# A change to a kernel

A Trainium2 kernel in raw Bass. Each change is traced through the code before it is run; then its result is given, and at the end why.

## The inputs

From the reference program:

~~~python
kernel_name = 'mk_gnn_resnorm_d4_gnn_r8_716dd4'
~~~

The reference program's inputs, by name, type and shape:

~~~text
x: float32 [6250, 64]
src: int32 [200000]
dst: int32 [200000]
edge_attr_128: float32 [200000, 128]
edge_attr_16: float32 [200000, 16]
edge_attr_64: float32 [200000, 64]
L0_gnn_W: float32 [64, 64]
L0_gnn_b: float32 [64]
L1_gnn_W1: float32 [64, 64]
L1_gnn_b1: float32 [64]
L1_gnn_W2: float32 [64, 64]
L1_gnn_b2: float32 [64]
L2_gnn_fc_w: float32 [128, 256]
L2_gnn_fc_b: float32 [128]
L2_gnn_bn1_w: float32 [128]
L2_gnn_bn1_b: float32 [128]
L2_gnn_bn2_w: float32 [64]
L2_gnn_bn2_b: float32 [64]
L3_gnn_We: float32 [2, 16, 64]
L3_gnn_be: float32 [2, 64]
L3_gnn_Wpre: float32 [2, 128, 64]
L3_gnn_bpre: float32 [2, 64]
L3_gnn_Wpost: float32 [2, 448, 64]
L3_gnn_bpost: float32 [2, 64]
L3_gnn_Wlin: float32 [2, 64, 64]
L3_gnn_blin: float32 [2, 64]
L3_gnn_gamma: float32 [2, 64]
L3_gnn_beta: float32 [2, 64]
~~~

## The kernel

This version passes the check below. Parts that the changes do not touch are left out, as marked.

~~~python
import concourse.bass as bass
from concourse import mybir
from contextlib import ExitStack
N, E, F = 6250, 200000, 64
P = 128
NT = -(-N // P)
NP = NT * P
LAST = N - (NT - 1) * P
J = 4
BLK = P * J
U = 4
NB = -(-(-(-(E // 2) // BLK)) // U) * U
H = NB * BLK
IT = NB // U
BASE1 = E - H
OVER = H - BASE1
BIG = 3e38
SOFT, GCN1, GCN2, STAT, MSG, PNA1, PNA2 = range(7)
GATHER = (SOFT, GCN1, GCN2, STAT, PNA1, PNA2)
SCANS = (SOFT, GCN1, GCN2, MSG, PNA1, PNA2)
PNA = (PNA1, PNA2)
UNITS = {SOFT: 3, GCN1: 1, GCN2: 1, MSG: 1, PNA1: 3, PNA2: 3}
GS = 4
GROUPS = [(a, min(a + GS, NT)) for a in range(0, NT, GS)]
NG = len(GROUPS)
class Ring:
    def __init__(self, sem, name, adds):
        self.sems = [sem(f"{name}{u}") for u in range(U)]
        self.adds, self.base, total = adds, {}, 0
        for p in range(7):
            self.base[p] = total
            total += adds.get(p, 0) * IT
    def done(self, engine, p, i, u, back=0):
        own = u >= back
        value = i * self.adds[p] + (self.base[p] + self.adds[p] * own)
        if not (isinstance(value, int) and value <= 0):
            engine.wait_ge(self.sems[u - back if own else u - back + U], value)
    def all_done(self, engine, p):
        for u in range(U):
            engine.wait_ge(self.sems[u], self.base[p] + IT * self.adds[p])
def gnn_kernel(nc, x, src, dst, ea128, ea16, ea64, W0, b0, W1, b1, W2, b2, fcw, fcb, bn1w, bn1b,
               bn2w, bn2b, We, be, Wpre, bpre, Wpost, bpost, Wlin, blin, gamma, beta, out):
    f32, bf16, i32, u16 = mybir.dt.float32, mybir.dt.bfloat16, mybir.dt.int32, mybir.dt.uint16
    ALU, ACT, AX = mybir.AluOpType, mybir.ActivationFunctionType, mybir.AxisListType
    dram = lambda name, shape, dt=f32: nc.dram_tensor(name, shape, dt, kind="Internal").ap()
    keep_d = dram("keep_d", (2, H), bf16)
    table_d = [dram(f"table_d{p}", (NP, F)) for p in range(4)]
    tsrc_d, tdst_d = dram("tsrc_d", (NP, 2 * F)), dram("tdst_d", (NP, 2 * F))
    runs1_d, runs3_d = dram("runs1_d", (2 * H, F)), dram("runs3_d", (2 * H, 3 * F))
    seed_d = dram("seed_d", (2 * H, 2 * F))
    total_d = dram("total_d", (NB, P, 2, BLK))
    ctx = ExitStack()
    with ctx:
        sb = lambda name, shape, dt=f32: ctx.enter_context(nc.sbuf_tensor(name, shape, dt))
        pb = lambda name, shape, dt=f32: ctx.enter_context(nc.psum_tensor(name, shape, dt))
        sem = lambda name: ctx.enter_context(nc.semaphore(name))
        ident, onesN = sb("ident", [P, P]), sb("onesN", [P, P])
        tri, ones = sb("tri", [P, P]), sb("ones", [P, P])
        valid = sb("valid", [P, 1])
        src_all = sb("src_all", [P, 2, NB, J], u16)
        dlo, dhi = sb("dlo", [P, 2, NB, J], bf16), sb("dhi", [P, 2, NB, J], bf16)
        iota = sb("iota", [P, P], bf16)
        idx_src = sb("idx_src", [P, U, 2 * J], i32)
        mid_i, mid_row = sb("mid_i", [2, 1], i32), sb("mid_row", [2, 2 * F])
        arena = sb("arena", [P, 2 * U * 2 * BLK])
        gat = arena[:, 0:U * 2 * BLK].rearrange("p (u j h c) -> p u j h c", u=U, j=J, h=2)
        seed = arena[:, U * 2 * BLK:2 * U * 2 * BLK].rearrange("p (u h j c) -> p u h j c", u=U, j=J, h=2)
        zbuf = arena[:, 0:U * 2 * BLK].rearrange("p (u n) -> p u n", u=U)
        ebuf = arena[:, U * 2 * BLK:2 * U * 2 * BLK].rearrange("p (u n) -> p u n", u=U)
        gat1 = arena[:, :].rearrange("p (u m) -> p u m", u=U)[:, :, 0:2 * J * F]
        attr = sb("attr", [P, 2, 2 * J * P])
        keep = sb("keep", [P, 2, 2 * BLK], bf16)
        neg, pos = sb("neg", [P, 2, 2 * BLK], bf16), sb("pos", [P, 2, 2 * BLK], bf16)
        res = sb("res", [P, 2, 3, BLK + 1])
        dif, expd = sb("dif", [P, 2, 2 * BLK]), sb("expd", [P, 2, 2 * BLK])
        eT = dif
        msg = dif[:, :, :].rearrange("p a (b n) -> p (a b) n", n=BLK)
        mex = sb("mex", [P, BLK])
        hot_lo = pos[:, :, :].rearrange("p s (n c) -> p s n c", c=P)
        hot_hi = sb("hot_hi", [P, 2, 2 * J, NT], bf16)
        obuf = sb("obuf", [P, 2, 2 * J * 3 * F])
        obuf_f = obuf[:, :, :].rearrange("p s n -> p (s n)")
        feat = sb("feat", [P, NT, 4 * F])
        xres, tab = sb("xres", [P, NT, F]), sb("tab", [P, NT, F])
        tmp, tmp2 = (arena[:, n * NT * F:(n + 1) * NT * F].rearrange("p (w c) -> p w c", c=F) for n in range(2))
        row0 = sb("row0", [P, 3 * F])
        cnt, pre, endf, flag, full, dinv, amp, mu, var = (
            sb(n, [P, NT]) for n in ("cnt", "pre", "endf", "flag", "full", "dinv", "amp", "mu", "var"))
        endi, starti = sb("endi", [P, NT], i32), sb("starti", [P, NT], i32)
        deglo, deghi = sb("deglo", [P, NT]), sb("deghi", [P, NT])
        aT = expd
        stats = feat[:, :, :].rearrange("p w c -> p (w c)")[:, 0:2 * NB * 6].rearrange("p (n k) -> p n k", k=6)
        agg2 = sb("agg2", [P, 2])
        bnsc, bnbi = sb("bnsc", [P, 2]), sb("bnbi", [P, 2])
        nrow = sb("nrow", [P, 4, F])
        col1 = sb("col1", [P, 4])
        w0T = sb("w0T", [F, F])
        w1s, w2s = sb("w1s", [F, F]), sb("w2s", [F, F])
        wdT, wsT, weT = sb("wdT", [F, P]), sb("wsT", [F, P]), sb("weT", [P, P])
        wtop, wbot = sb("wtop", [F, 2, F]), sb("wbot", [F, 2, F])
        weS, weST = sb("weS", [16, 2, F]), sb("weST", [F, 2, 16])
        cS = sb("cS", [16, 2, F])
        wblk = sb("wblk", [P, 2, J, P])
        wpost = obuf_f[:, 0:512].rearrange("p (l n c) -> p l n c", l=2, n=4)
        wpostT = obuf_f[0:F, 512:1536].rearrange("p (l n c) -> p l n c", l=2, n=4)
        wlin = sb("wlin", [F, 2, F])
        wcomb = sb("wcomb", [P, 2, 2, 2 * F])
        vecs = sb("vecs", [F, 2, 2])
        vecb = obuf_f[0:F, 1536:2048].rearrange("p (l n c) -> p l n c", l=2, n=2)
        fcraw, wraw0 = obuf_f[:, 2048:2304], obuf_f[0:F, 2304:2304 + F]
        B = {n: sb("B" + n, [P, k * F]) for n, k in (
            ("b0", 1), ("b1", 1), ("b2", 1), ("fcb", 2), ("bn2w", 1), ("bn2b", 1), ("bpre", 2),
            ("blin", 2), ("gamma", 2), ("beta", 2))}
        bnw_c, bnb_c = sb("bnw_c", [P, 2]), sb("bnb_c", [P, 2])
        pm = pb("pm", [P, 2, BLK])
        pt = pb("pt", [P, 3, BLK])
        pe_ = pb("pe_", [P, 2, BLK])
        ph = pb("ph", [P, BLK])
        one = lambda ps, k=1: {p: k for p in ps}
        ring = lambda name, adds: Ring(sem, name, adds)
        s_idx = ring("s_idx", one(GATHER))
        s_gat = ring("s_gat", one(GATHER, 2 * J * 16))
        s_att = ring("s_att", {SOFT: 32, STAT: 32, MSG: 64, PNA1: 32, PNA2: 32})
        s_kee = ring("s_kee", one((*SCANS, STAT), 32))
        s_neg = ring("s_neg", one((SOFT, *PNA)))
        s_eT = ring("s_eT", one((STAT, *PNA)))
        s_eC = ring("s_eC", one((STAT, *PNA)))
        s_col = ring("s_col", one(GATHER))
        s_zero_out = ring("s_zero_out", one((GCN1, GCN2), 16))
        s_sed = ring("s_sed", one((STAT,), 32))
        s_seT = ring("s_seT", one((STAT,)))
        s_cus = ring("s_cus", one(GATHER))
        s_hot = ring("s_hot", one((SOFT,)))
        s_hus = ring("s_hus", one((SOFT,)))
        s_dif = ring("s_dif", one((SOFT,)))
        s_exp = ring("s_exp", one((SOFT,)))
        s_abs = ring("s_abs", one((MSG,)))
        s_e1 = ring("s_e1", one((MSG,)))
        s_ln = ring("s_ln", one((MSG,)))
        s_sp = ring("s_sp", one((MSG,)))
        s_sg = ring("s_sg", one((MSG,)))
        s_res = ring("s_res", one((*SCANS, STAT)))
        s_row = ring("s_row", one(SCANS))
        s_rev = ring("s_rev", one(SCANS))
        s_out = ring("s_out", one((*SCANS, STAT), 16))
        s_lk = ring("s_lk", {SOFT: 3, MSG: 3, **one((GCN1, GCN2, STAT, *PNA), 0)})
        s_c, s_ld, s_w, s_wp, s_wc, s_wd = (sem(n) for n in ("s_c", "s_ld", "s_w", "s_wp", "s_wc", "s_wd"))
        s_kw, s_kd, s_dve, s_pre, s_zero = (sem(n) for n in ("s_kw", "s_kd", "s_dve", "s_pre", "s_zero"))
        s_h, s_cum, s_cnt, s_end, s_endg, s_r0, s_free = (sem(n) for n in (
            "s_h", "s_cum", "s_cnt", "s_end", "s_endg", "s_r0", "s_free"))
# ... lines 151 to 158 left out
        def feats(w, c):
            return feat[:, w, c * P:(c + 1) * P]
        ENDS = (SOFT, GCN1, GCN2, MSG, PNA1, PNA2)
        CALLS = [
# ... lines 163 to 168 left out
            (feats, P, 2, lambda c: wcomb[:, 0, c, :], 2 * F),
            (lambda w, c: feat[:, w, 0:F], F, 1, lambda c: wtop[:, 1, :], F),
            (feats, P, 2, lambda c: wcomb[:, 1, c, :], 2 * F),
        ]
        STEPS = [(k, g, c) for k, call in enumerate(CALLS) for g in range(NG) for c in range(call[2])]
        first_step = {k: next(n for n, s in enumerate(STEPS) if s[0] == k) for k in range(len(CALLS))}
        calls_before = {SOFT: 0, GCN1: 2, GCN2: 3, STAT: 5, MSG: 5, PNA1: 6, PNA2: 8}
        LOADED = 16 * (4 + 2 * 10 + 6 + 4 + 8 + 2)
        TABLE = {GCN1: 16, GCN2: 32, STAT: 64, PNA1: 80, PNA2: 96}
        SKIP = OVER % BLK
        assert OVER // BLK == 1
        wide = feat[:, :, :].rearrange("p w c -> p (w c)").bitcast(i32)
        EW = 2 * H // P
        cur_i, prev_i, src_i, dst_i, lo_i, hi_i = (wide[:, n * EW:(n + 1) * EW] for n in range(6))
        as_blocks = lambda a: a.rearrange("p (h b j) -> p h b j", h=2, j=J)
        flat = lambda a: a[:, :, :, :].rearrange("p h b j -> p (h b j)")
        keep_w = hot_lo[:, :, :, :].rearrange("p s n c -> p (s n c)")[:, 0:EW]
        blk = lambda i, u: i * U + u
        @block.sync
        def _(sp):
            nload = 0
            def load(o, i):
                nonlocal nload
                sp.dma_start(o, i).then_inc(s_ld, 16)
                nload += 1
            for h, e0 in ((0, 0), (1, BASE1)):
                for to, of in ((dst_i, dst), (src_i, src)):
                    sp.dma_start(as_blocks(to)[:, h, :, :], of[e0:e0 + H].rearrange("(b p j) -> p b j", p=P, j=J))\
                      .then_inc(s_pre, 16)
            half = H // P
# ... lines 199 to 216 left out
                load(vecs[:, l, 0:1], be[l, :].rearrange("(c a) -> c a", a=1))
                load(vecs[:, l, 1:2], bpost[l, :].rearrange("(c a) -> c a", a=1))
            for n, v in (("b0", b0), ("b1", b1), ("b2", b2), ("fcb", fcb), ("bn2w", bn2w), ("bn2b", bn2b)):
                load(B[n][:, :], v.rearrange("(a c) -> a c", a=1).broadcast_to([P, v.shape[0]]))
            for n, v in (("bpre", bpre), ("blin", blin), ("gamma", gamma), ("beta", beta)):
                load(B[n][:, :], v.rearrange("(a l) c -> a (l c)", a=1).broadcast_to([P, 2 * F]))
            for part in range(2):
                for h in range(2):
                    at = slice(h * F, h * F + F)
                    load(bnw_c[at, part:part + 1], bn1w[part * F:part * F + F].rearrange("(c a) -> c a", a=1))
                    load(bnb_c[at, part:part + 1], bn1b[part * F:part * F + F].rearrange("(c a) -> c a", a=1))
            sp.wait_ge(s_zero, 1)
            load(xres[:, 0:NT - 1, :], x[0:(NT - 1) * P, :].rearrange("(w p) c -> p w c", p=P))
            load(xres[0:LAST, NT - 1, :], x[(NT - 1) * P:N, :])
            assert nload * 16 == LOADED
            sp.wait_ge(s_wc, 1)
            for l in range(2):
                for j in range(J):
                    for h in range(2):
                        r = h * F + j * 16
                        sp.dma_start(wblk[r:r + 16, l, j, h * F:h * F + F], cS[:, l, :]).then_inc(s_wd, 16)
            sp.dma_start(mid_i[:, :], dst[H:H + 1].rearrange("(a n) -> a n", a=1).broadcast_to([2, 1])).then_inc(s_mi, 16)
            sp.wait_ge(s_kw, 1)
            for h in range(2):
                sp.dma_start(keep_d[h, :].rearrange("(p n) -> p n", p=P), keep_w[:, h * half:(h + 1) * half]).then_inc(s_kd, 16)
            sp.wait_ge(s_kd, 32)
            def attr_load(p, i, u):
                if p not in (SOFT, STAT, MSG, *PNA):
                    return
                (s_abs if p == MSG else s_col).done(sp, p, i, u, back=2)
                b = blk(i, u)
                for h, e0 in ((0, 0), (1, BASE1)):
                    rows = bass.ds(b * BLK + e0, BLK)
                    if p == SOFT:
                        to = attr[:, u % 2, 0:2 * J * F].rearrange("p (j h c) -> p j h c", j=J, h=2)[:, :, h, :]
                        of = ea64[rows, :].rearrange("(p j) c -> p j c", j=J)
                    elif p == STAT:
                        to = attr[:, u % 2, h * J * P:(h + 1) * J * P]
                        of = ea128[rows, :].rearrange("(p j) c -> p (j c)", j=J)
                    elif p in PNA:
                        to = attr[:, u % 2, h * F:h * F + F]
                        of = ea16[rows, :].rearrange("(p j) c -> p (j c)", j=J)
                    if p == MSG:
                        for part in range(2):
                            sp.dma_start(attr[h * F:h * F + F, u % 2, part * BLK:(part + 1) * BLK],
                                         total_d[bass.ds(b, 1), part * F:part * F + F, h, :]
                                         .rearrange("a c n -> (a c) n")).then_inc(s_att.sems[u], 16)
                    else:
                        sp.dma_start(to, of).then_inc(s_att.sems[u], 16)
            def seed_work(p, i, u):
                b = blk(i, u)
                if p in (GCN1, GCN2):
                    r0 = (0, H)[p == GCN2]
                    sp.dma_start(seed_d[bass.ds(b * BLK + r0, BLK), :].rearrange("(p j) c -> p (j c)", j=J),
                                 attr[:, 0, 0:J * 2 * F]).then_inc(s_zero_out.sems[u], 16)
                elif p == STAT:
                    s_seT.done(sp, p, i, u, back=U)
                    for h in range(2):
                        sp.dma_start(seed[:, u, h, :, :].rearrange("p j c -> p (j c)"),
                                     seed_d[bass.ds(b * BLK + h * H, BLK), :].rearrange("(p j) c -> p (j c)", j=J))\
                          .then_inc(s_sed.sems[u], 16)
            def mask_load(p, i, u):
                if u % 2:
                    return
                s_res.done(sp, p, i, u, back=U - 1)
                if p == STAT:
                    for h, to in enumerate((keep, neg)):
                        sp.dma_start(to[:, u // 2, :],
                                     keep_d[h:h + 1, bass.ds(blk(i, u) * BLK, 2 * BLK)].broadcast_to([P, 2 * BLK]))\
                          .then_inc(s_kee.sems[u], 16)
                    return
                for h in range(2):
                    sp.dma_start(keep[h * F:h * F + F, u // 2, :],
                                 keep_d[h:h + 1, bass.ds(blk(i, u) * BLK, 2 * BLK)].broadcast_to([F, 2 * BLK]))\
                      .then_inc(s_kee.sems[u], 16)
            ntab = 0
            for p in range(7):
                if p == GCN1:
                    sp.wait_ge(s_at0, 1)
                if p == STAT:
                    s_zero_out.all_done(sp, GCN2)
                    sp.wait_ge(s_td, 16 * 4)
                    sp.wait_ge(s_mid, 16)
                    sp.wait_ge(s_sc, 16 * NT)
                    sp.dma_start(seed_d[H + OVER:H + OVER + 1, :], mid_row[0:1, :]).then_inc(s_mi, 16)
                    sp.wait_ge(s_mi, 32)
                if p == MSG:
                    s_out.all_done(sp, STAT)
                for u in range(U):
                    mask_load(p, 0, u)
                    seed_work(p, 0, u)
                    attr_load(p, 0, u)
                with sp.Fori(1, IT) as i:
                    for u in range(U):
                        mask_load(p, i, u)
                        seed_work(p, i, u)
                        attr_load(p, i, u)
                if p == STAT:
                    s_out.all_done(sp, STAT)
                    sp.dma_start(eT[:, 0, 0:BLK - SKIP], total_d[OVER // BLK, :, 1, SKIP:BLK]).then_inc(s_t1, 16)
                    continue
                s_out.all_done(sp, p)
                r, k = (runs3_d, 3) if UNITS[p] == 3 else (runs1_d, 1)
                if p > 0:
                    sp.wait_ge(s_free, ENDS.index(p))
                sp.dma_start(row0[:, 0:k * F], r[H - 1:H, :].broadcast_to([P, k * F])).then_inc(s_r0, 16)
                if p == GCN2:
                    sp.wait_ge(s_tb, 3)
                    sp.dma_start(tsrc_d.rearrange("(w p) c -> p w c", p=P), feat[:, :, 0:2 * F]).then_inc(s_td, 16)
                    sp.wait_ge(s_tb, 4)
                    sp.dma_start(tdst_d.rearrange("(w p) c -> p w c", p=P), feat[:, :, 2 * F:4 * F]).then_inc(s_td, 16)
                elif p != PNA2:
                    n = {SOFT: 0, GCN1: 1, MSG: 2, PNA1: 3}[p]
                    sp.wait_ge(s_tb, {0: 1, 1: 2, 2: 5, 3: 6}[n])
                    sp.dma_start(table_d[n].rearrange("(w p) c -> p w c", p=P), tab[:, :, :]).then_inc(s_td, 16)
            sp.wait_ge(s_tb, 7)
# ... lines 333 to 336 left out
        def _(g):
# ... lines 338 to 351 left out
            def rows(p, i, u):
                s_idx.done(g, p, i, u)
                s_col.done(g, p, i, u, back=U)
                g.sem_inc(s_go, 1)
                table = {SOFT: x, GCN1: table_d[0], GCN2: table_d[1], STAT: tsrc_d,
                         PNA1: table_d[2], PNA2: table_d[3]}[p]
                for h in range(2):
                    for j in range(J):
                        to = gat[:, u, j, h, :] if p == STAT else gat1[:, u, (j * 2 + h) * F:(j * 2 + h + 1) * F]
                        idx = idx_src[:, u, h * J + j:h * J + j + 1]
                        g.indirect_dma_start(out=to, out_offset=None, in_=table,
                                             in_offset=bass.IndirectOffsetOnAxis(ap=idx, axis=0))\
                         .then_inc(s_gat.sems[u], 16)
            nend = 0
            for p in range(7):
                if p != MSG:
                    if p != SOFT:
                        g.wait_ge(s_td, TABLE[p])
                    if p == STAT:
                        g.wait_ge(s_mi, 16)
                        g.indirect_dma_start(out=mid_row[:, :], out_offset=None, in_=tdst_d,
                                             in_offset=bass.IndirectOffsetOnAxis(ap=mid_i[:, 0:1], axis=0)).then_inc(s_mid, 16)
                        for q in (GCN1, GCN2):
                            s_zero_out.all_done(g, q)
                        for w in range(NT):
                            g.indirect_dma_start(out=seed_d, out_offset=bass.IndirectOffsetOnAxis(ap=starti[:, w:w + 1], axis=0),
                                                 in_=feat[:, w, 2 * F:4 * F], in_offset=None,
                                                 bounds_check=2 * H - 1, oob_is_err=False).then_inc(s_sc, 16)
                    for u in range(U):
# ... lines 381 to 388 left out
                if p > 0:
                    g.wait_ge(s_free, ENDS.index(p))
                r, k = (runs3_d, 3) if UNITS[p] == 3 else (runs1_d, 1)
                for w in range(NT):
                    g.indirect_dma_start(out=feat[:, w, F:F + k * F], out_offset=None, in_=r,
                                         in_offset=bass.IndirectOffsetOnAxis(ap=endi[:, w:w + 1], axis=0))\
                     .then_inc(s_endg, 16)
        @block.tensor
        def _(pe):
# ... lines 398 to 400 left out
            def tp(o, i, k):
                return nc.tensor.transpose(o, i, ident[0:k, 0:k])
# ... lines 403 to 420 left out
            last.then_inc(s_w, 1)
            pe.wait_ge(s_wc, 1)
            pe.wait_ge(s_wd, 16 * 16)
            def turn_features(p, i, u):
                if p not in (STAT, *PNA):
                    return
                s_att.done(pe, p, i, u)
                s_eC.done(pe, p, i, u, back=1)
                if p == STAT:
                    for h in range(2):
                        for j in range(J):
                            last = nc.tensor.transpose(pe_[:, h, j:BLK:J], attr[:, u % 2, (h * J + j) * P:(h * J + j + 1) * P], ident[:, :])
                else:
                    last = nc.tensor.transpose(pe_[:, 0, 0:P], attr[:, u % 2, 0:P], ident[:, :])
                last.then_inc(s_eT.sems[u], 1)
            def columns(p, i, u):
# ... lines 437 to 439 left out
                s_gat.done(pe, p, i, u)
                s_cus.done(pe, p, i, u, back=2)
                if p == SOFT:
                    s_att.done(pe, p, i, u)
                if p in (STAT, *PNA):
                    s_eC.done(pe, p, i, u)
                if p == STAT:
                    for h in range(2):
                        to = (pm[:, h, :], pt[:, 1 + h, :])[s]
                        mm(to, weT[:, :], eT[:, s, h * BLK:(h + 1) * BLK], start=True, stop=False, skip_group_check=True)
                        for j in range(J):
                            last = mm(to[:, j:BLK:J], gat[:, u, j, h, :], ident[:, :],
                                      start=False, stop=True, skip_group_check=True)
                else:
                    for j in range(J):
                        to = pm[:, s, j:BLK:J]
                        if p == SOFT:
                            mm(to, attr[:, u % 2, j * P:(j + 1) * P], ident[:, :], start=True, stop=False, skip_group_check=True)
                        if p in PNA:
                            mm(to, wblk[:, PNA.index(p), j, :], eT[:, s, 0:P], start=True, stop=False, skip_group_check=True)
                        last = mm(to, gat1[:, u, j * P:(j + 1) * P], ident[:, :],
                                  start=(p in (GCN1, GCN2)), stop=True, skip_group_check=True)
                last.then_inc(s_col.sems[u], 1)
            def turn_seeds(p, i, u):
                if p != STAT:
                    return
                s_sed.done(pe, p, i, u)
                s_res.done(pe, p, i, u, back=1)
                for h in range(2):
                    for j in range(J):
                        last = nc.tensor.transpose((pt[:, 0, :], ph[:, :])[h][:, j:BLK:J], seed[:, u, h, j, :], ident[:, :])
                last.then_inc(s_seT.sems[u], 1)
            def turn_back(p, i, u):
# ... lines 473 to 480 left out
                s_res.done(pe, p, i, u)
                s_rev.done(pe, p, i, u, back=1)
                for k in range(UNITS[p]):
                    for j in range(J):
# ... lines 485 to 487 left out
            def small_product(n, o, w, v):
                pe.wait_ge(s_p2s, n)
                mm(o, w, v, start=True, stop=True).then_inc(s_p2d, 1)
            def node_matmuls(calls):
                steps = [n for n, s in enumerate(STEPS) if s[0] in calls]
                def turn(n):
                    k, gr, c = STEPS[n]
                    rows_, width = CALLS[k][0], CALLS[k][1]
                    if n == first_step[k]:
                        pe.wait_ge(s_in, k + 1)
                    if n >= 2:
                        pe.wait_ge(s_tc, n - 1)
                    a, z = GROUPS[gr]
                    for w in range(a, z):
                        last = nc.tensor.transpose(pe_[0:width, n % 2, (w - a) * P:(w - a + 1) * P], rows_(w, c), ident[:, :])
                    last.then_inc(s_tr, 1)
                def product(n):
                    k, gr, c = STEPS[n]
                    _, width, chunks, weight, cols = CALLS[k]
                    G = k * NG + gr
                    pe.wait_ge(s_tc, n + 1)
                    if c == 0 and G >= 2:
                        pe.wait_ge(s_po, G - 1)
                    a, z = GROUPS[gr]
                    for w in range(a, z):
                        last = mm(pm[:, G % 2, (w - a) * cols:(w - a + 1) * cols], aT[0:width, n % 2, (w - a) * P:(w - a + 1) * P],
                                  weight(c), start=(c == 0 and w == a), stop=(c == chunks - 1), skip_group_check=True)
                    last.then_inc(s_mm, 1)
                turn(steps[0])
                for n in steps:
                    if n + 1 <= steps[-1] and STEPS[n + 1][0] == STEPS[n][0]:
                        turn(n + 1)
                        product(n)
# ... lines 521 to 524 left out
            for p in range(7):
                if p == SOFT:
                    pe.wait_ge(s_wc, 2)
                    mm(ph[:, 0:NT], hot_lo[:, 1, 0, :], hot_hi[:, 1, 0, :], start=True, stop=False, skip_group_check=True).then_inc(s_h, 1)
                if p != SOFT:
# ... lines 530 to 534 left out
                def body(i, end):
                    for u in range(U):
                        nxt, nx2 = (i + (u + 1) // U, (u + 1) % U), (i + (u + 2) // U, (u + 2) % U)
                        if not (end and u + 1 >= U):
                            columns(p, *nxt)
                        if not (end and u + 2 >= U):
                            turn_features(p, *nx2)
                        if not (end and u + 1 >= U):
                            turn_seeds(p, *nxt)
                        turn_back(p, i, u)
# ... lines 545 to 577 left out
                elif p == PNA1:
# ... lines 579 to 581 left out
                    node_matmuls([7])
                elif p == PNA2:
                    node_matmuls([8])
                    small_product(7, ph[:, 0:F], onesN[:, :], nrow[:, 0, :])
                    small_product(8, ph[:, F:2 * F], onesN[:, :], nrow[:, 1, :])
        @block.scalar
        def _(act):
            A = nc.scalar.activation
            def masks(p, i, u):
                if p not in (SOFT, *PNA) or u % 2:
                    return
                v = u // 2
                s_kee.done(act, p, i, u)
                s_res.done(act, p, i, u, back=U - 1)
                if p in PNA:
                    A(pos[:, v, :], keep[:, v, :], ACT.Copy, scale=-BIG, bias=BIG)
                A(neg[:, v, :], keep[:, v, :], ACT.Copy, scale=BIG, bias=-BIG).then_inc(s_neg.sems[u], 1)
            def rows_out(p, i, u):
                s_row.done(act, p, i, u)
                s_out.done(act, p, i, u, back=2)
                K, s = UNITS[p], u % 2
                to = obuf[:, s, 0:2 * J * K * F]
                for k in range(K):
                    last = A(to.rearrange("p (h j k c) -> p k j h c", h=2, j=J, k=K)[:, k, :, :, :],
                             pt[:, k, :].rearrange("p (j h c) -> p j h c", j=J, h=2), ACT.Copy)
                last.then_inc(s_rev.sems[u], 1)
                s_rev.done(act, p, i, u)
                r = runs3_d if K == 3 else runs1_d
                act.dma_start(r.rearrange("(h n) c -> h n c", h=2)[:, bass.ds(blk(i, u) * BLK, BLK), :]
                              .rearrange("h (p j) c -> p h (j c)", j=J),
                              to.rearrange("p (h q) -> p h q", h=2)).then_inc(s_out.sems[u], 16)
            def features(p, i, u):
                s_eT.done(act, p, i, u)
                s_col.done(act, p, i, u, back=2)
                s = u % 2
                if p == STAT:
                    A(eT[:, s, :], pe_[:, :, :].rearrange("p h n -> p (h n)"), ACT.Copy).then_inc(s_eC.sems[u], 1)
                else:
                    A(eT[:, s, 0:P], pe_[:, 0, 0:P], ACT.Copy).then_inc(s_eC.sems[u], 1)
            def logs(i, u):
                s_abs.done(act, MSG, i, u)
                A(ebuf[:, u, :], ebuf[:, u, :], ACT.Exp, scale=-1.0).then_inc(s_e1.sems[u], 1)
                s_e1.done(act, MSG, i, u)
                A(ebuf[:, u, :], ebuf[:, u, :], ACT.Ln, bias=1.0).then_inc(s_ln.sems[u], 1)
            def gate(i, u):
                s_sp.done(act, MSG, i, u)
                A(zbuf[:, u, 0:BLK], zbuf[:, u, 0:BLK], ACT.Exp).then_inc(s_sg.sems[u], 1)
            def body(p, i, end):
                for u in range(U):
                    nxt, nx2 = (i + (u + 1) // U, (u + 1) % U), (i + (u + 2) // U, (u + 2) % U)
                    if p in (STAT, *PNA) and not (end and u + 2 >= U):
                        features(p, *nx2)
                    masks(p, i, u)
# ... lines 635 to 638 left out
                    if p == STAT:
                        s_cus.done(act, p, i, u)
                        act.dma_start(total_d[bass.ds(blk(i, u), 1), :, :, :].rearrange("a p h n -> (a p) (h n)"),
                                      expd[:, s, :]).then_inc(s_out.sems[u], 16)
                        continue
                    if p == MSG:
                        if not (end and u + 2 >= U):
                            logs(*nx2)
                        if not (end and u + 1 >= U):
                            gate(*nxt)
                        if u > 0:
                            rows_out(p, i, u - 1)
                        elif not (isinstance(i, int) and i == 0):
                            rows_out(p, i - 1, U - 1)
                        continue
                    rows_out(p, i, u)
            def node_copies(calls):
                for n, (k, gr, c) in enumerate(STEPS):
                    if k not in calls:
                        continue
                    act.wait_ge(s_tr, n + 1)
                    if n >= 2:
                        act.wait_ge(s_mm, n - 1)
                    width, cols = CALLS[k][1], (GROUPS[gr][1] - GROUPS[gr][0]) * P
                    A(aT[0:width, n % 2, 0:cols], pe_[0:width, n % 2, 0:cols], ACT.Copy).then_inc(s_tc, 1)
            asked = 0
            def small(o, i, f, **kw):
                nonlocal asked
                asked += 1
                act.wait_ge(s_a2s, asked)
                A(o, i, f, **kw).then_inc(s_a2d, 1)
            act.wait_ge(s_wc, 1)
            for p in range(7):
                if p in (STAT, *PNA):
                    features(p, 0, 0)
                    features(p, 0, 1)
                if p == MSG:
                    small(col1[:, 2:4], col1[:, 0:2], ACT.Sqrt)
                    act.wait_ge(s_wc, 3)
                    act.preload_act_table_set("natural_log_exp_and_others")
                    logs(0, 0)
# ... lines 680 to 701 left out
                elif p == MSG:
# ... lines 703 to 706 left out
                    node_copies([5])
                elif p == PNA1:
                    node_copies([6])
                    small(nrow[:, 2, :], nrow[:, 2, :], ACT.Sqrt)
                    node_copies([7])
                elif p == PNA2:
                    node_copies([8])
                    small(nrow[:, 2, :], nrow[:, 2, :], ACT.Sqrt)
                    small(var[:, :], var[:, :], ACT.Sqrt)
        @block.vector
        def _(dve):
            V = nc.vector
            TT, TS, STT, SCAN = V.tensor_tensor, V.tensor_scalar, V.scalar_tensor_tensor, V.tensor_tensor_scan
            chain = 0
            def link(ins):
                nonlocal chain
                chain += 1
                ins.then_inc(s_dve, 1)
                dve.wait_ge(s_dve, chain)
            asked = [0, 0]
            def ask_scalar():
                asked[0] += 1
                dve.sem_inc(s_a2s, 1)
                dve.wait_ge(s_a2d, asked[0])
            def ask_tensor():
                asked[1] += 1
                dve.sem_inc(s_p2s, 1)
                dve.wait_ge(s_p2d, asked[1])
# ... lines 735 to 748 left out
            def copy_indices(p, i, u, new):
                b = new
                last = TS(idx_src[:, u, :].rearrange("p (h j) -> p h j", h=2), src_all[:, :, bass.ds(b, 1), :].rearrange("p h a j -> p h (a j)"), 0.0, None, ALU.add)
                last.then_inc(s_idx.sems[u], 1)
            link(V.tensor_copy(flat(src_all), src_i))
# ... lines 754 to 767 left out
            for l in range(2):
                link(V.tensor_copy(wpostT[:, l, :, :].rearrange("c n q -> c (n q)"), pt[0:F, l, :]))
            dve.sem_inc(s_wp, 1)
            dve.wait_ge(s_w, 2)
            for l in range(2):
                for c in range(2):
                    for k in range(2):
                        link(V.tensor_copy(wcomb[:, l, c, k * F:(k + 1) * F], pe_[:, l, (2 * k + c) * F:(2 * k + c + 1) * F]))
                v = slice(l * F, l * F + F)
                link(TT(B["blin"][:, v], pe_[:, l, 4 * F:5 * F], B["blin"][:, v], ALU.add))
                link(TT(B["bpre"][:, v], pe_[:, l, 5 * F:6 * F], B["bpre"][:, v], ALU.add))
                link(V.tensor_copy(cS[:, l, :], pe_[0:16, l, 6 * F:7 * F]))
            dve.sem_inc(s_wc, 1)
            dve.wait_ge(s_kd, 32)
            for s in range(2):
                link(V.memset(hot_lo[:, s, 0, :], 0.0))
                link(V.memset(hot_hi[:, s, 0, :], 0.0))
            dve.sem_inc(s_wc, 1)
            dve.wait_ge(s_h, 1)
            def scan(p, u, k, mask, data, mul=False, low=False):
                s = u % 2
                return SCAN(res[:, s, k, 1:BLK + 1], mask, data, res[:, 1 - s, k, BLK:BLK + 1],
                            ALU.mult if mul else ALU.add, ALU.add if mul else ALU.min if low else ALU.max)
            def chained_on(p, i, u, n, ins):
                ins.then_inc(s_lk.sems[u], 1)
                dve.wait_ge(s_lk.sems[u], i * s_lk.adds[p] + (s_lk.base[p] + n))
            def scaled(i, u):
                s_att.done(dve, MSG, i, u)
                TS(zbuf[:, u, 0:BLK], attr[:, u % 2, 0:BLK], bnsc[:, 0:1], bnbi[:, 0:1], ALU.mult, ALU.add)
                chained_on(MSG, i, u, 1, TS(zbuf[:, u, BLK:], attr[:, u % 2, BLK:2 * BLK], bnsc[:, 1:2], bnbi[:, 1:2],
                                            ALU.mult, ALU.add))
                TS(ebuf[:, u, :].bitcast(i32), zbuf[:, u, :].bitcast(i32), 0x7fffffff, None, ALU.bitwise_and).then_inc(s_abs.sems[u], 1)
            def softplus(i, u):
                s_ln.done(dve, MSG, i, u)
                STT(zbuf[:, u, 0:BLK], zbuf[:, u, 0:BLK], 0.0, ebuf[:, u, 0:BLK], ALU.min, ALU.subtract).then_inc(s_sp.sems[u], 1)
                chained_on(MSG, i, u, 2, STT(msg[:, u, :], zbuf[:, u, BLK:], 0.0, ebuf[:, u, BLK:], ALU.max, ALU.add))
            def step(p, i, u, end):
                s, v, half = u % 2, u // 2, slice((u % 2) * BLK, (u % 2) * BLK + BLK)
                nlink = 0 if p != MSG else 2
                def chained(ins):
                    nonlocal nlink
                    nlink += 1
                    chained_on(p, i, u, nlink, ins)
                if p in GATHER:
                    s_col.done(dve, p, i, u)
                    if not end:
                        copy_indices(p, i, u, i * U + (u + U))
                if p == MSG:
                    if not (end and u + 2 >= U):
                        scaled(i + (u + 2) // U, (u + 2) % U)
                    if not (end and u + 1 >= U):
                        softplus(i + (u + 1) // U, (u + 1) % U)
                if p in SCANS:
                    s_row.done(dve, p, i, u, back=2)
                    s_res.done(dve, p, i, u, back=1)
                if p in (SOFT, *PNA):
                    s_neg.done(dve, p, i, u - u % 2)
                else:
                    s_kee.done(dve, p, i, u - u % 2)
                col = pm[:, s, :]
                if p in (GCN1, GCN2):
# ... lines 829 to 831 left out
                    dve.sem_inc(s_cus.sems[u], 1)
                elif p in PNA:
                    scan(p, u, 0, keep[:, v, half], col, mul=True)
                    scan(p, u, 1, pos[:, v, half], col, low=True)
# ... lines 836 to 838 left out
                elif p == SOFT:
                    V.tensor_copy(res[:, s, 0, 0:1], res[:, 1 - s, 0, BLK:BLK + 1])
                    chained(scan(p, u, 0, neg[:, v, half], col))
                    R = res[:, s, 0, 1:BLK + 1]
                    chained(TT(dif[:, s, 0:BLK], res[:, s, 0, 0:BLK], neg[:, v, half], ALU.add))
                    TT(dif[:, s, BLK:], col, R, ALU.subtract)
                    TT(dif[:, s, 0:BLK], dif[:, s, 0:BLK], R, ALU.subtract).then_inc(s_dif.sems[u], 1)
                    s_hus.done(dve, p, i, u, back=2)
                    for hot, part, n in ((hot_lo, dlo, P), (hot_hi, dhi, NT)):
                        last = TT(hot[:, s, :, :].rearrange("p (h j) c -> p h j c", h=2),
                                  part[:, :, bass.ds(i * U + u, 1), :].rearrange("p h a j -> p h (a j)").unsqueeze(3).broadcast_to([P, 2, J, n]),
                                  iota[:, 0:n].unsqueeze(1).unsqueeze(1).broadcast_to([P, 2, J, n]), ALU.is_equal)
                    last.then_inc(s_hot.sems[u], 1)
# ... lines 852 to 857 left out
                elif p == STAT:
                    s_res.done(dve, p, i, u, back=1)
                    s_seT.done(dve, p, i, u)
                    for h in range(2):
                        last = scan(p, u, h, (keep, neg)[h][:, v, half], (pt[:, 0, :], ph[:, :])[h], mul=True)
                    last.then_inc(s_res.sems[u], 1)
                    s_out.done(dve, p, i, u, back=2)
                    s_res.done(dve, p, i, u)
                    for h in range(2):
# ... lines 867 to 869 left out
                    for h in range(2):
                        V.bn_stats(stats[:, bass.ds(i * U + (u + h * NB), 1), :].rearrange("p a k -> p (a k)"),
                                   expd[:, s, h * BLK:(h + 1) * BLK])
                elif p == MSG:
                    s_sg.done(dve, p, i, u)
                    chained(TT(msg[:, u, :], msg[:, u, :], zbuf[:, u, 0:BLK], ALU.mult))
                    scan(p, u, 0, keep[:, v, half], msg[:, u, :], mul=True).then_inc(s_res.sems[u], 1)
            def edge_pass(p):
                link(V.memset(res[:, 1, :, BLK:BLK + 1], 0.0))
                if p in GATHER and p != SOFT:
                    for u in range(U):
                        copy_indices(p, 0, u, u)
# ... lines 882 to 894 left out
            by_f = lambda a: a.rearrange("p w c -> p c w")
            part = lambda k: feat[:, :, k * F:(k + 1) * F]
            def keep_valid(a):
                link(TS(a[:, NT - 1, :], a[:, NT - 1, :], valid[:, 0:1], None, ALU.mult))
            def layer_norm(a, t, o):
                link(V.reduce_sum(mu[:, :], a, axis=AX.X))
                link(TS(mu[:, :], mu[:, :], 1.0 / F, None, ALU.mult))
                link(TT(a, a, over_f(mu[:, :]), ALU.subtract))
                link(TT(t, a, a, ALU.mult))
                link(V.reduce_sum(var[:, :], t, axis=AX.X))
                link(TS(var[:, :], var[:, :], 1.0 / F, 1e-5, ALU.mult, ALU.add))
                ask_scalar()
                link(V.reciprocal(var[:, :], var[:, :]))
                link(TT(o, a, over_f(var[:, :]), ALU.mult))
# ... lines 909 to 924 left out
            def node_call(k, post):
                dve.sem_inc(s_in, 1)
                cols = CALLS[k][4]
                nstep = [n for n, s in enumerate(STEPS) if s[0] == k]
                for g, (a, z) in enumerate(GROUPS):
                    last = nstep[0] + (g + 1) * CALLS[k][2]
                    dve.wait_ge(s_mm, last)
                    G = k * NG + g
                    post(a, z, pm[:, G % 2, 0:(z - a) * cols].rearrange("p (n c) -> p n c", c=cols)).then_inc(s_po, 1)
                dve.wait_ge(s_po, (k + 1) * NG)
            def ends(p):
                n = ENDS.index(p) + 1
                dve.wait_ge(s_endg, n * NT * 16)
                dve.wait_ge(s_r0, n * 16)
            def whole_sum(k):
                link(TT(tmp[:, :, :], over_w(row0[:, 0:F]), over_f(flag[:, :]), ALU.mult))
                link(TT(part(k), part(k), tmp[:, :, :], ALU.add))
                link(TT(part(k), part(k), over_f(full[:, :]), ALU.mult))
            def table_free(p):
                if p in TABLE:
                    dve.wait_ge(s_td, TABLE[p])
# ... lines 946 to 1000 left out
            def extreme(k, op, sign):
                link(TS(mu[:, :], flag[:, :], 1.0, sign * BIG, ALU.subtract, ALU.mult))
                link(TT(tmp[:, :, :], over_w(row0[:, (k - 1) * F:k * F]), over_f(flag[:, :]), ALU.mult))
                link(TT(tmp[:, :, :], tmp[:, :, :], over_f(mu[:, :]), ALU.add))
            T, T2 = tmp[:, :, :], tmp2[:, :, :]
            X, TAB = xres[:, :, :], tab[:, :, :]
            edge_pass(SOFT)
            link(V.memset(attr[:, :, :], 0.0))
            dve.sem_inc(s_at0, 1)
            counts()
# ... lines 1011 to 1098 left out
                def post(a, z, o):
                    link(TT(tmp[:, a:z, :], o[:, :, F:2 * F], amp[:, a:z].unsqueeze(2).broadcast_to([P, z - a, F]), ALU.mult))
                    return TT(tmp[:, a:z, :], tmp[:, a:z, :], o[:, :, 0:F], ALU.add)
# ... lines 1102 to 1114 left out
_INS = ["x", "src", "dst", "edge_attr_128", "edge_attr_16", "edge_attr_64", "L0_gnn_W", "L0_gnn_b",
# ... lines 1116 to 1119 left out
def kernel(**inputs):
# ... lines 1121 to 1126 left out
    for name in _INS:
        a = _np.ascontiguousarray(inputs[name])
        arrays[f"in_{name}_dram"] = a
        args.append(nc.dram_tensor(f"in_{name}_dram", a.shape, _mybir.dt.from_np(a.dtype), kind="ExternalInput").ap())
    args.append(nc.dram_tensor("out_0_dram", (6250, 64), _mybir.dt.float32, kind="ExternalOutput").ap())
# ... lines 1132 to 1135 left out
~~~

## The check

Each version is built for the chip and then run in the instruction-level simulator with its race detector on. The run must end, and the outputs must be finite and agree with the reference within bounds. A version can fail by a data race, a semaphore race, a deadlock, NaN or inf, wrong values, a read of memory that it has not written, or a refusal by the build. The simulator fills memory that was never written with NaN and refuses most reads of bytes that still belong to an earlier tile. The race detector takes semaphore waits and drains, with what follows from them, as order. Queue order serves between TensorE's matmuls and transposes, except in the row-tile case below; on another engine it does not order a compute instruction's write after an earlier compute instruction's read, whatever the distance. It also counts as data races, when nothing orders them, two engines on one PSUM bank and 32-partition quadrant, reads included; two matmuls from different row tiles of one tiling mode into one bank and quadrant; and two Pool instructions in which different Q7 cores both read or both write the same 16 partitions, the cores being counted from each operand's start partition. A wait on an engine's compute instruction covers its earlier compute instructions. Most reads of SBUF or PSUM bytes last written under another tensor's name are refused, padding included.

## Change 1, to the kernel above

~~~diff
--- before.py
+++ after.py
@@ -62,6 +62,8 @@
         iota = sb("iota", [P, P], bf16)
         idx_src = sb("idx_src", [P, U, 2 * J], i32)
         mid_i, mid_row = sb("mid_i", [2, 1], i32), sb("mid_row", [2, 2 * F])
+        feat = sb("feat", [P, NT, 4 * F])
+        feat_f = feat[:, :, :].rearrange("p w c -> p (w c)")
         arena = sb("arena", [P, 2 * U * 2 * BLK])
         gat = arena[:, 0:U * 2 * BLK].rearrange("p (u j h c) -> p u j h c", u=U, j=J, h=2)
         seed = arena[:, U * 2 * BLK:2 * U * 2 * BLK].rearrange("p (u h j c) -> p u h j c", u=U, j=J, h=2)
@@ -74,13 +76,13 @@
         res = sb("res", [P, 2, 3, BLK + 1])
         dif, expd = sb("dif", [P, 2, 2 * BLK]), sb("expd", [P, 2, 2 * BLK])
         eT = dif
+        totals = feat_f[:, 0:U * 2 * BLK].rearrange("p (u n) -> p u n", u=U)
         msg = dif[:, :, :].rearrange("p a (b n) -> p (a b) n", n=BLK)
         mex = sb("mex", [P, BLK])
         hot_lo = pos[:, :, :].rearrange("p s (n c) -> p s n c", c=P)
         hot_hi = sb("hot_hi", [P, 2, 2 * J, NT], bf16)
         obuf = sb("obuf", [P, 2, 2 * J * 3 * F])
         obuf_f = obuf[:, :, :].rearrange("p s n -> p (s n)")
-        feat = sb("feat", [P, NT, 4 * F])
         xres, tab = sb("xres", [P, NT, F]), sb("tab", [P, NT, F])
         tmp, tmp2 = (arena[:, n * NT * F:(n + 1) * NT * F].rearrange("p (w c) -> p w c", c=F) for n in range(2))
         row0 = sb("row0", [P, 3 * F])
@@ -241,10 +243,17 @@
                 sp.dma_start(keep_d[h, :].rearrange("(p n) -> p n", p=P), keep_w[:, h * half:(h + 1) * half]).then_inc(s_kd, 16)
             sp.wait_ge(s_kd, 32)
             def attr_load(p, i, u):
-                if p not in (SOFT, STAT, MSG, *PNA):
+                b = blk(i, u)
+                if p == MSG and u % 2 == 0:
+                    s_abs.done(sp, p, i, u, back=U - 1)
+                    for h in range(2):
+                        for part in range(2):
+                            sp.dma_start(totals[h * F:h * F + F, u:u + 2, part * BLK:(part + 1) * BLK],
+                                         total_d[bass.ds(b, 2), part * F:part * F + F, h, :]
+                                         .rearrange("a c n -> c a n")).then_inc(s_att.sems[u], 16)
+                if p not in (SOFT, STAT, *PNA):
                     return
-                (s_abs if p == MSG else s_col).done(sp, p, i, u, back=2)
-                b = blk(i, u)
+                s_col.done(sp, p, i, u, back=2)
                 for h, e0 in ((0, 0), (1, BASE1)):
                     rows = bass.ds(b * BLK + e0, BLK)
                     if p == SOFT:
@@ -256,13 +265,7 @@
                     elif p in PNA:
                         to = attr[:, u % 2, h * F:h * F + F]
                         of = ea16[rows, :].rearrange("(p j) c -> p (j c)", j=J)
-                    if p == MSG:
-                        for part in range(2):
-                            sp.dma_start(attr[h * F:h * F + F, u % 2, part * BLK:(part + 1) * BLK],
-                                         total_d[bass.ds(b, 1), part * F:part * F + F, h, :]
-                                         .rearrange("a c n -> (a c) n")).then_inc(s_att.sems[u], 16)
-                    else:
-                        sp.dma_start(to, of).then_inc(s_att.sems[u], 16)
+                    sp.dma_start(to, of).then_inc(s_att.sems[u], 16)
             def seed_work(p, i, u):
                 b = blk(i, u)
                 if p in (GCN1, GCN2):
@@ -302,6 +305,7 @@
                     sp.wait_ge(s_mi, 32)
                 if p == MSG:
                     s_out.all_done(sp, STAT)
+                    sp.wait_ge(s_wc, 3)
                 for u in range(U):
                     mask_load(p, 0, u)
                     seed_work(p, 0, u)
@@ -792,9 +796,9 @@
                 ins.then_inc(s_lk.sems[u], 1)
                 dve.wait_ge(s_lk.sems[u], i * s_lk.adds[p] + (s_lk.base[p] + n))
             def scaled(i, u):
-                s_att.done(dve, MSG, i, u)
-                TS(zbuf[:, u, 0:BLK], attr[:, u % 2, 0:BLK], bnsc[:, 0:1], bnbi[:, 0:1], ALU.mult, ALU.add)
-                chained_on(MSG, i, u, 1, TS(zbuf[:, u, BLK:], attr[:, u % 2, BLK:2 * BLK], bnsc[:, 1:2], bnbi[:, 1:2],
+                s_att.done(dve, MSG, i, u - u % 2)
+                TS(zbuf[:, u, 0:BLK], totals[:, u, 0:BLK], bnsc[:, 0:1], bnbi[:, 0:1], ALU.mult, ALU.add)
+                chained_on(MSG, i, u, 1, TS(zbuf[:, u, BLK:], totals[:, u, BLK:2 * BLK], bnsc[:, 1:2], bnbi[:, 1:2],
                                             ALU.mult, ALU.add))
                 TS(ebuf[:, u, :].bitcast(i32), zbuf[:, u, :].bitcast(i32), 0x7fffffff, None, ALU.bitwise_and).then_inc(s_abs.sems[u], 1)
             def softplus(i, u):
~~~

### Trace

1. The hunks, in order.
 - `feat` is declared before `arena`, and `feat_f` is its flat view.
 - `totals` is a new view of `feat` columns 0 to U*2*BLK = 4096, split by u. The old `feat` declaration is removed.
 - `attr_load` for MSG now issues only at even u. It waits on `s_abs` with back=U-1 and issues four DMAs of [64, 2, 512], which fill `totals[.., u:u+2, ..]` and increment `s_att.sems[u]`.
 - The old MSG branch is removed, along with its DMAs into `attr` for every u. The `s_col` wait remains for SOFT, STAT and PNA.
 - `sp` gains `sp.wait_ge(s_wc, 3)` before MSG.
 - `scaled` waits on `s_att` of u - u%2 and reads `totals`.
 - The line `s_att = ring("s_att", {SOFT: 32, STAT: 32, MSG: 64, PNA1: 32, PNA2: 32})` is not altered.

2. Space and names. `feat` keeps its shape [P, 49, 256], so the SBUF sum does not grow. It has 12544 columns and `totals` uses 4096 of them. `totals` is a view of the tensor `feat`, so DMA writes and VectorE reads go under one name. No space or naming fault follows.

3. DMA shapes. For u=2, h=1, part=1 the destination is partitions 64 to 127, slots 2 and 3, columns 512 to 1023. The source is `total_d[bass.ds(b, 2), 64:128, 1, :]`, turned to c a n, which is [64, 2, 512]. Partitions come from dim 0 only, as the Trainium skill's SBUF page demands. With b = 4i+2 the last pair is 194 and 195 of NB = 196, in bounds.

4. Do the first MSG loads overwrite live bytes of `feat`? `stats` occupies columns 0 to 2*196*6 = 2352, inside `totals`. `bn_stats` writes it during STAT, and the aggregation that reads it is in lines left out. The new wait `sp.wait_ge(s_wc, 3)` is the same value ScalarE awaits after its Sqrt of `col1`, consistent with a release after aggregation. The increment itself is not printed, so only that much can be said. The DMA out of `feat` into `tsrc_d` and `tdst_d` is covered by `sp.wait_ge(s_td, 16 * 4)`, and the scatters by `sp.wait_ge(s_sc, 16 * NT)`, both before STAT. Could the new wait itself hang? The `s_t1` load is issued by `sp` in STAT before `continue`, so it precedes the wait; no printed line makes the third `s_wc` depend on an MSG load.

5. Reuse of a pair inside MSG. At i=0 the value for u=0 is 0*1 + base[MSG], with base 0 because MSG is the only pass of `s_abs`, and `own` is false. That wait is skipped, rightly. At i=1, u=0 it waits `s_abs.sems[1]` >= 1, which is `scaled(0,1)`; slot 0 was read earlier by `scaled(0,0)`. At i=1, u=2 it waits `sems[3]` >= 1, which is `scaled(0,3)`. Each `s_abs` increment follows `chained_on`, whose wait covers both reads of `totals`. At i=48 the values are 48 and the pattern holds. Reuse is ordered.

6. Does MSG progress? VectorE at step (i,0) calls `scaled(i,2)`. Its load needs abs (i-1,3), done in step (i-1,1), and `mask_load(i,2)` needs `s_res` of (i-1,3), already issued before step (i,0). At step (i,2), `scaled(i+1,0)` needs abs (i,1) and `s_res` of (i,1), both earlier. MSG runs through.

7. The value awaited in MSG. Pair load (i,0) adds 4*16 = 64 to `sems[0]`, matching adds[MSG] = 64. `scaled(i,0)` and `scaled(i,1)` both wait 64i + base + 64 on `sems[0]`. The next load on that semaphore comes only after abs (i,1), so increments of two trips do not mix. The even semaphores are exact.

8. What of the odd semaphores? `Ring.__init__` forms one base for all u: `total += adds.get(p, 0) * IT`. With IT = 49: base[SOFT] = 0, base[STAT] = 1568, base[MSG] = 3136, base[PNA1] = 3136 + 64*49 = 6272. `s_att.sems[1]` receives 1568 in SOFT and 1568 in STAT, so 3136. In MSG it now receives nothing, because the only MSG increments are under `u % 2 == 0`. `s_kee` has a similar even-only pattern, but its printed waits use u - u%2 too; that must be checked for `s_att` after MSG.

9. PNA1 on TensorE: `turn_features` does `s_att.done(pe, p, i, u)` with plain u. For i=0, u=1 it waits `sems[1]` >= 0*32 + 6272 + 32 = 6304. `attr_load(PNA1, 0, 1)` brings it to 3136 + 32 = 3168. Even all 49 trips of PNA1 would give 4704, and PNA2 too only 6272, still under 6304. So the wait can never pass, whatever order applies.

10. Does another increment fill the gap? Printed increments of `s_att.sems` are all in `attr_load`, and the removed block was the one giving odd u its 64 per trip. Even u reaches 6272 + 32 = 6304 in trip 0, so u=0 passes. ScalarE in `features(p, 0, 1)` waits `s_eT` of u=1, which only that transpose raises. PE halts there, `s_eC` and `s_col` for it never come, and VectorE stays in the PNA1 pass. The prologue and the calls of `body` are left out, but `body` calls `turn_features(p, *nx2)`, which reaches odd u as well, and ScalarE's prologue needs (0,1).

11. Other places. Gathers of MSG ends write `feat[:, w, F:2F]`, overlapping `totals`; the waits in front of them are partly left out, and they need the finished `runs1_d`, which depends on every read of `totals`. `attr` in PNA1 is no longer touched by MSG; its older readers are ordered by STAT's column increments. No earlier certain fault shows.

12. Weighing. MSG itself should complete correctly. The certain fault is the missing 3136 on the odd `s_att` semaphores, met at PNA1 trip 0, u=1. The forecast is that the kernel stops there with TensorE waiting for ever. A race over `stats` before the third `s_wc` is only a remote possibility.

Verdict before the run: it deadlocks (chance of passing: 2 in 100).

### Result

The version deadlocked.

~~~text
DeadlockException: Deadlock detected!
simulate(): machine quiescent with 8 timeline(s) still parked — deadlock:
  Core 0: PE waits for SP, SP waits for PE.
  The program has branches, so an instruction said to be still to come may never run.
  Core 0: PE is stuck at I-5658 (EventSemaphore, just before kernel.py:438): s_att1 (Sem109) is 3168 and must be >= 6304. SP I-748 (DMACopy, kernel.py:268) would add 16, but comes 15 instructions after I-702, where SP is stuck; 5 more instructions would add to it.
  Core 0: SP is stuck at I-702 (DMACopy, kernel.py:268): s_col1 (Sem129) is 196 and must be >= 197. PE I-5670 (Matmult, kernel.py:464) would add 1, but comes 10 instructions after I-5658, where PE is stuck; 5 more instructions would add to it.
  Core 0: DVE is stuck at I-10545 (TensorScalarPtr, kernel.py:793): s_neg0 (Sem116) is 49 and must be >= 50. ACT I-8004 (Activation, kernel.py:602) would add 1, but comes 6 instructions after I-7996, where ACT is stuck; 5 more instructions would add to it.
  Core 0: ACT is stuck at I-7996 (EventSemaphore, just before kernel.py:624): s_eT1 (Sem121) is 49 and must be >= 50. PE I-5659 (Matmult, kernel.py:438) would add 1, but comes 1 instruction after I-5658, where PE is stuck; 5 more instructions would add to it.
  Core 0: PL is stuck at I-2772 (EventSemaphore, just before kernel.py:366): s_idx1 (Sem101) is 197 and must be >= 198. DVE I-10551 (TensorScalarPtr, kernel.py:755) would add 1, but comes 4 instructions after I-10545, where DVE is stuck; 4 more in
~~~

## Trying a fix

Steps 8 and 9 found it: `s_att1` stands at 3168 = 3136 + 32 and PE wants 6272 + 32 = 6304. A repair must give all four semaphores equal MSG increments, so each pair splits its four DMAs between both and `scaled` awaits both.

~~~diff
--- before.py
+++ after.py
@@ -123,5 +123,5 @@
         s_idx = ring("s_idx", one(GATHER))
         s_gat = ring("s_gat", one(GATHER, 2 * J * 16))
-        s_att = ring("s_att", {SOFT: 32, STAT: 32, MSG: 64, PNA1: 32, PNA2: 32})
+        s_att = ring("s_att", {SOFT: 32, STAT: 32, MSG: 32, PNA1: 32, PNA2: 32})
         s_kee = ring("s_kee", one((*SCANS, STAT), 32))
         s_neg = ring("s_neg", one((SOFT, *PNA)))
@@ -251,5 +251,5 @@
                             sp.dma_start(totals[h * F:h * F + F, u:u + 2, part * BLK:(part + 1) * BLK],
                                          total_d[bass.ds(b, 2), part * F:part * F + F, h, :]
-                                         .rearrange("a c n -> c a n")).then_inc(s_att.sems[u], 16)
+                                         .rearrange("a c n -> c a n")).then_inc(s_att.sems[u + h], 16)
                 if p not in (SOFT, STAT, *PNA):
                     return
@@ -797,5 +797,6 @@
                 dve.wait_ge(s_lk.sems[u], i * s_lk.adds[p] + (s_lk.base[p] + n))
             def scaled(i, u):
-                s_att.done(dve, MSG, i, u - u % 2)
+                for q in range(2):
+                    s_att.done(dve, MSG, i, u - u % 2 + q)
                 TS(zbuf[:, u, 0:BLK], totals[:, u, 0:BLK], bnsc[:, 0:1], bnbi[:, 0:1], ALU.mult, ALU.add)
                 chained_on(MSG, i, u, 1, TS(zbuf[:, u, BLK:], totals[:, u, BLK:2 * BLK], bnsc[:, 1:2], bnbi[:, 1:2],
~~~

Each semaphore of `s_att` now gets two increments of 16 per MSG trip, so `base[PNA1]` is 3136 + 32 * 49 = 4704 for even and odd u, and the first PNA1 wait is 4736, which two loads reach. Both halves of `totals` are awaited before any read, and a pair is refilled only after the odd `s_abs`. No space is added. The remaining risk is a hazard on `feat` after MSG, in left-out lines; it seems small. Chance of passing: 88 in 100.

The patched version passed the check.

The run confirms that the kernel gets past the PNA1 stop and that `feat` shows no hazard under the check; the patched version was not run on a chip. The patch cures the fault. It gives up no pair load; at odd `u` the two waits in `scaled` repeat those at even `u`. "A repair must give all four semaphores equal MSG increments" is too strong: a base per semaphore would also serve.

## Why change 1 failed

The rule comes from `Ring`: it keeps one base for all of a ring's semaphores, so each semaphore that a wait uses must by then have received the declared adds of every earlier pass. Before the change, the MSG branch issued its four DMAs at every `u` on `s_att.sems[u]`, which met the declaration. A chip would hang too, since the increments that remain cannot reach the awaited value; the Trainium skill's page on debugging hangs lists unsatisfiable semaphore waits as a cause.

The trace in hindsight. Steps 8 and 9 decided it. Step 8 has a false aside: of `s_kee`, "its printed waits use u - u%2 too". In `masks` the wait is `s_kee.done(act, p, i, u)` with plain `u`, harmless because odd `u` returns first.

Step 4 rested on the unprinted third `s_wc` increment and step 11 on partly unprinted waits. The stop in PNA1 shows that MSG ran through, as step 6 argued. The possible race over `stats` in step 12 was no fault under the checker: the patched version keeps those lines.

To carry over. When loads of a semaphore ring are merged so that only some of its semaphores are incremented, recompute each semaphore's running total against the shared base, and check the waits of later passes on the semaphores that were left out.
